# A change to a kernel

A Trainium2 kernel in raw Bass. Each change is traced through the code before it is run; then its result is given, and at the end why.

## The inputs

The reference program's inputs, by name, type and shape:

~~~text
x: float32 [50000, 128]
src: int32 [25000]
dst: int32 [25000]
edge_attr_128: float32 [25000, 128]
edge_attr_16: float32 [25000, 16]
edge_attr_4: float32 [25000, 4]
edge_type_5: int32 [25000]
node_vec1: float32 [50000, 1]
L0_gnn_W: float32 [4, 128, 128]
L0_gnn_We: float32 [4, 128, 128]
L0_gnn_att_src: float32 [4, 128]
L0_gnn_att_dst: float32 [4, 128]
L0_gnn_att_edge: float32 [4, 128]
L0_gnn_bias: float32 [4, 128]
L0_gnn_ln_gamma: float32 [4, 128]
L0_gnn_ln_beta: float32 [4, 128]
L1_gnn_relvecs: float32 [3, 5, 128]
L1_gnn_lin_w: float32 [3, 128, 128]
L1_gnn_lin_b: float32 [3, 128]
L1_gnn_ln_w: float32 [3, 128]
L1_gnn_ln_b: float32 [3, 128]
L2_gnn_Ws0: float32 [128, 128]
L2_gnn_Wn0: float32 [128, 128]
L2_gnn_b0: float32 [128]
L2_gnn_Ws1: float32 [128, 128]
L2_gnn_Wn1: float32 [128, 128]
L2_gnn_b1: float32 [128]
L2_gnn_Ws2: float32 [128, 128]
L2_gnn_Wn2: float32 [128, 128]
L2_gnn_b2: float32 [128]
L3_gnn_W_sc0: float32 [32, 32]
L3_gnn_W_sc1: float32 [32, 32]
L3_gnn_W_l10: float32 [32, 32]
L3_gnn_W_l11: float32 [32, 32]
L3_gnn_W_mlp1: float32 [16, 64]
L3_gnn_W_mlp2: float32 [64, 128]
L3_gnn_W_l2a: float32 [32, 32]
L3_gnn_W_l2b: float32 [32, 32]
L3_gnn_W_l2c: float32 [32, 32]
L3_gnn_W_l2d: float32 [32, 32]
L3_gnn_A0: float32 [32, 1]
L3_gnn_A1: float32 [32, 1]
~~~

## The kernel

This version passes the check below. Parts that the changes do not touch are left out, as marked.

~~~python
from contextlib import ExitStack
import concourse.bass as bass
from concourse import mybir
F32 = mybir.dt.float32
U8 = mybir.dt.uint8
I32 = mybir.dt.int32
U32 = mybir.dt.uint32
ALU = mybir.AluOpType
ACT = mybir.ActivationFunctionType
AX_X = mybir.AxisListType.X
P = 128
D = 128
KT = 4
BLOCK = P * KT
# ... lines 15 to 19 left out
TW = 132
T0W = 136
ONE, AS, AD, MAP = 128, 129, 130, 132
XB, NA = T0W, T0W + D
REC = 32
R_DST, R_SRC, R_TYPE, R_SH, R_LEN, R_TE = 0, 1, 2, 4, 8, 24
# ... lines 26 to 32 stand in the diff
    def mark(self, ins):
        self.k += 1
        ins.then_inc(self.sem, 1)
        return self.k
    def need(self, k):
        self.eng.wait_ge(self.sem, self.base + k)
    def run(self, ins):
        self.need(self.mark(ins))
    def close(self):
        assert self.k <= self.per, self.k
        if self.k < self.per:
            self.eng.sem_inc(self.sem, self.per - self.k)
class Block:
    def __init__(self, n, i, m):
        self.n, self.i, self.m, self.s2, self.s4, self.t4 = n, i, m, m % 2, m % 4, i + m // 4
class Pass:
# ... lines 49 to 56 left out
    def sb(self, name, shape, dt=F32):
        return self.ctx.enter_context(self.nc.sbuf_tensor(f"{self.name}_{name}", shape, dt))
    def ps(self, name, banks=1):
        return self.ctx.enter_context(self.nc.psum_tensor(f"{self.name}_{name}", [P, 512] if banks == 1 else [P, banks, 512], F32))
    def sem(self, name):
        self.owned.append(self.nc.alloc_semaphore(f"{self.name}_{name}"))
        return self.owned[-1]
    def sems(self, name, n):
        return [self.sem(f"{name}{k}") for k in range(n)]
    def block(self):
        return self.ctx.enter_context(self.nc.Block())
def spread(ap, n):
    return ap.unsqueeze(1).to_broadcast([ap.shape[0], n, ap.shape[1]])
def fan(ap, n):
    return ap.unsqueeze(2).to_broadcast([ap.shape[0], ap.shape[1], n])
def backward(ap):
    (ps, pn), (fs, fn) = ap.ap
    return bass.AP(ap.tensor, ap.offset + fs * (fn - 1), [[ps, pn], [-fs, fn]])
def done(eng, sem, b, back=0):
    if not isinstance(b.n, int) or b.n >= back:
        eng.wait_ge(sem, b.n + (1 - back))
def landed(eng, sems, b, back=0, each=16):
    if not isinstance(b.n, int) or b.n >= back:
        eng.wait_ge(sems[b.s4], (b.t4 + (1 if back == 0 else 0)) * each)
# ... lines 81 to 85 left out
def times(eng, steps, n, loop=True):
# ... lines 87 to 104 left out
class Kernel:
# ... lines 106 to 108 left out
        self.G = C // KT
# ... lines 110 to 112 left out
        self.KG = self.G
        self.HALF = K // 2
        self.ND = K * P
        assert self.HALF <= P and K % 2 == 0 and self.NBLK % 2 == 0
    def dram(self, name, shape, dt=F32):
        return self.nc.dram_tensor(name, shape, dt, kind="Internal").ap()
    def dense_at(self, ap, n, f0=0, f1=None):
        v = ap[0:self.NP, f0:f1 if f1 else ap.shape[1]]
        return v.rearrange("(b p k) d -> b p k d", p=P, k=KT)[bass.ds(n, 1)].rearrange("b p k d -> (b p) k d")
    def slot_at(self, ap, base, n, f1=None):
        v = ap[base:base + self.ND, 0:f1 if f1 else ap.shape[1]]
        return v.rearrange("(b p k) d -> b p k d", p=P, k=KT)[bass.ds(n, 1)].rearrange("b p k d -> (b p) k d")
    def build(self):
        nc, C, K, NP, ND, HALF, KG = self.nc, self.C, self.K, self.NP, self.ND, self.HALF, self.KG
        self.rec_s = self.dram("records", (1 + ND + 1, REC))
        self.rec_d = self.rec_s[1:1 + ND]
        self.same_d = self.dram("same_as_before", (ND,), U8)
        self.ic_d = self.dram("slot_shares", (ND,))
        self.terms_d = self.dram("logit_terms_of_edges", (2, 4, P, K))
        self.t0w = self.dram("gat_rows0", (NP, 2 * T0W))
        self.t0 = self.t0w[:, 0:T0W]
        self.d0 = self.dram("gat_slots0", (ND, D))
        self.tab = [None] + [self.dram(f"gat_rows{l}", (NP + ND, TW)) for l in range(1, 4)]
# ... lines 136 to 142 stand in the diff
        self.hTs = [self.dram(f"sage_slots_t{l}", (KG, P, BLOCK)) for l in range(3)]
        self.based = self.dram("base_slots", (ND, D))
        self.f = self.dram("features", (NP + ND, D))
        with ExitStack() as ctx:
            def keep(name, shape, dt=F32):
                return ctx.enter_context(nc.sbuf_tensor(name, shape, dt))
# ... lines 149 to 161 left out
            with ExitStack() as gat:
# ... lines 163 to 170 left out
                self.Wg = gat.enter_context(nc.sbuf_tensor("Wg", [P, 4, TW], F32))
                self.cg = gat.enter_context(nc.sbuf_tensor("cg", [P, 4, TW], F32))
# ... lines 173 to 182 left out
                self.H = gat.enter_context(nc.sbuf_tensor("H", [P, K, T0W], F32))
                self.lt = gat.enter_context(nc.sbuf_tensor("logit_terms", [P, 2, K], F32))
                self.pw = gat.enter_context(nc.sbuf_tensor("pw", [P, K], F32))
                self.pl = gat.enter_context(nc.sbuf_tensor("pl", [P, K], F32))
                self.te2 = gat.enter_context(nc.sbuf_tensor("te2", [P, K], F32))
                first = 0
                for l in range(4):
# ... lines 190 to 192 left out
                        self.plain_rows(l, first, (self.NBLK - first) // (4 - l))
                        first += (self.NBLK - first) // (4 - l)
                    with ExitStack() as marks:
                        self.same = marks.enter_context(nc.sbuf_tensor(f"same_run{l}", [P, ND], U8))
                        self.soft(l)
# ... lines 198 to 204 stand in the diff
            for l in range(3):
                self.run(f"s{l}", lambda q: SageSlots(self, q, l))
            self.run("tp", lambda q: PathSlots(self, q))
    def plain_rows(self, l, lo, n):
        with Pass(self.nc, f"p{l}") as q:
# ... lines 210 to 215 left out
        block = q.block()
        @block.sync
        def _(sp):
            times(sp, [x for s in streams for x in s.sync(sp)], self.KG)
            for s in streams:
                s.stores_landed(sp)
        @block.gpsimd
        def _(pool):
            for s in streams:
                s.gpsimd(pool)
        @block.tensor
        def _(pe):
            times(pe, [x for s in streams for x in s.tensor(pe)], self.KG)
            for s in streams:
                s.last_tensor(pe)
        @block.scalar
        def _(act):
            times(act, [x for s in streams for x in s.scalar(act)], self.KG)
        @block.vector
        def _(v):
            times(v, [x for s in streams for x in s.vector(v)], self.KG)
            for s in streams:
                s.last_vector(v)
    def records(self):
        a, C, G, K, NP, rec_s, ident = self.a, self.C, self.G, self.K, self.NP, self.rec_s, self.ident
        ND = self.ND
        NJ = NP // P
        with Pass(self.nc, "rec") as q:
            rec = q.sb("rec", [P, C, REC])
# ... lines 245 to 257 left out
            wld, ld, eld = q.sem("weights_in"), q.sem("loaded"), q.sems("edges_in", 4)
            idr, wt, wtk, vm, vk = (q.sem(n) for n in ("ident_ready", "we_turned", "we_kept", "vte_made", "vte_kept"))
            tr, tk, dm, dk = (q.sem(n) for n in ("edges_turned", "edges_kept", "dots_made", "dots_kept"))
# ... lines 261 to 264 left out
            def _(sp):
# ... lines 266 to 271 left out
                def load(b):
                    done(sp, tr, b, 4)
                    sp.dma_start(ea[:, b.s4, :, :], e_v[bass.ds(b.n, 1)].rearrange("g p k d -> (g p) k d")).then_inc(eld[b.s4], 16)
# ... lines 275 to 293 left out
            def _(pool):
                pool.memset(ident[:, :], 0.0).then_inc(idr, 1)
                pool.wait_ge(idr, 1)
                pool.affine_select(out=ident[:, :], in_=ident[:, :], compare_op=ALU.not_equal, fill=1.0,
                                   base=0, pattern=[[-1, P]], channel_multiplier=1).then_inc(idr, 1)
# ... lines 299 to 304 left out
            def _(pe):
# ... lines 306 to 315 left out
                def turn(b):
                    landed(pe, eld, b)
                    done(pe, tk, b, 2)
                    for k in range(KT):
                        mm = pe.transpose(psE[b.s2][:, k * P:(k + 1) * P], ea[:, b.s4, k, :], ident[:, :])
                    mm.then_inc(tr, 1)
                def dots(b):
# ... lines 323 to 355 left out
    def order(self):
        a, C, G, ident, rec_d = self.a, self.C, self.G, self.ident, self.rec_d
        moved = self.dram("records_moved", (C * P, REC))
        with Pass(self.nc, "order") as q:
# ... lines 360 to 372 left out
            before = q.sb("before", [P, BLOCK])
            hit = q.sb("hit", [P, 2, BLOCK])
            got = q.sb("got", [P, 1])
            rec = q.sb("rec", [P, REC])
# ... lines 377 to 379 left out
            row_in, row_used, ch, ixr, rec_in, put, gate, mvd, num, vgate = (q.sem(n) for n in ("row_in", "row_used", "steps", "index_ready", "record_in",
# ... lines 381 to 419 left out
            def _(pe):
                pe.wait_ge(on, 1)
                pe.wait_ge(dr, 1)
                pe.matmul(pd[0:1, 0:1], drops[:, :], ones[:, :], start=True, stop=True).then_inc(dm, 1)
# ... lines 424 to 466 left out
    def graph(self):
        K, KG, HALF, ND, ident, rec_s = self.K, self.KG, self.HALF, self.ND, self.ident, self.rec_s
        RW = P + 2
# ... lines 470 to 472 left out
            before = q.sb("before", [HALF, 2, P], U8)
# ... lines 474 to 487 left out
            pr, pc = q.ps("rows", 4), q.ps("cols")
# ... lines 489 to 623 left out
        a, ident, Wg, cg = self.a, self.ident, self.Wg, self.cg
# ... lines 625 to 661 left out
            def _(act):
                act.wait_ge(tr, 1)
                act.activation(WT[:, :, :].rearrange("p l d -> p (l d)"), pt[:, :], ACT.Copy).then_inc(tk, 1)
# ... lines 665 to 689 left out
        a, K, NP, NBLK, ident = self.a, self.K, self.NP, self.NBLK, self.ident
# ... lines 691 to 699 left out
            tr, tk, mm_, om, xm, ir = (q.sem(n) for n in ("turned", "turned_kept", "product_made", "result_ready", "x_ready", "index_ready"))
# ... lines 701 to 704 left out
                def load(b):
                    landed(sp, xstored, b, 4)
                    sp.dma_start(x[:, b.s4, :, 0:D], self.dense_at(a["x"], b.n)).then_inc(xin[b.s4], 16)
                def store(b):
                    done(sp, om, b)
                    sp.sem_inc(gate, 1)
                    sp.dma_start(self.dense_at(self.t0w, b.n, 0, TW), res[:, b.s4]).then_inc(stored[b.s4], 16)
# ... lines 712 to 733 left out
                def turn(b):
                    landed(pe, xin, b)
                    done(pe, tk, b, 2)
                    for k in range(KT):
                        mm = pe.transpose(pT[b.s2][:, k * P:(k + 1) * P], x[:, b.s4, k, 0:D], ident[:, :])
                    mm.then_inc(tr, 1)
# ... lines 740 to 747 left out
            def _(act):
                def keep(b):
                    done(act, tr, b)
                    done(act, mm_, b, 2)
                    act.activation(xT[:, b.s2, :], pT[b.s2][:, :], ACT.Copy).then_inc(tk, 1)
                times(act, [(keep, 0)], NBLK)
# ... lines 754 to 773 left out
        gr, va, bs, ag, s2, rr2, gate, nb, nm = (q.sem(n) for n in ("gamma_done", "x_added", "stats_made", "aggregated", "deviation2_ready",
                                                                 "scale2_ready", "gate", "shift_ready", "normed"))
        return e, xin, gr, va, bs, ag, s2, rr2, gate, nb, nm
    def end_steps(self, parts, y_of, rr, y_ready, r_ready, x_at, stored, gamma_row):
        e, xin, gr, va, bs, ag, s2, rr2, gate, nb, nm = parts
# ... lines 779 to 846 left out
        K, HALF, ident, H = self.K, self.HALF, self.ident, self.H
# ... lines 848 to 866 left out
            def _(sp):
                sp.dma_start(self.same[:, :], self.same_d.partition_broadcast(P)).then_inc(held, 16)
                sp.wait_ge(held, 16)
# ... lines 870 to 958 left out
            def _(act):
                act.wait_ge(dn, 1)
                act.activation(self.pw[:, :], self.pw[:, :], ACT.Exp)
                act.activation(self.pl[:, :], self.pl[:, :], ACT.Exp).then_inc(ex, 1)
    def slots(self, l):
        K, KG, NP, ND, ident, H = self.K, self.KG, self.NP, self.ND, self.ident, self.H
        end = l == 3
        with Pass(self.nc, f"d{l}") as q:
            hs = q.sb("hs", [P, 4, KT, D])
# ... lines 968 to 985 left out
                wm, rsc, om, ac = (q.sem(n) for n in ("product_made", "scaled", "result_ready", "heads_kept"))
# ... lines 987 to 990 left out
                def load(b):
                    done(sp, um, b, 4)
                    sp.dma_start(hs[:, b.s4], self.slot_at(here, base, b.n, D)).then_inc(hin[b.s4], 16)
                def store(b):
                    if end:
                        done(sp, nm, b)
                        sp.dma_start(self.slot_at(self.n0, NP, b.n), e_out[:, b.s4]).then_inc(stored[b.s4], 16)
                    else:
                        done(sp, om, b)
                        sp.dma_start(self.slot_at(self.tab[l + 1], NP, b.n), res[:, b.s4]).then_inc(stored[b.s4], 16)
# ... lines 1001 to 1005 left out
                def turn(b):
                    done(pe, um, b)
                    done(pe, scn, b, 2)
                    for k in range(KT):
                        mm = pe.transpose(pT[b.s2][:, k * P:(k + 1) * P], u[:, b.s4, k, :], ident[:, :])
                    mm.then_inc(tr, 1)
# ... lines 1012 to 1023 left out
                def rows(b):
                    done(pe, scn, b)
                    done(pe, gr, b, 2)
                    for k in range(KT):
                        mm = pe.transpose(pY[b.s2][:, k * P:(k + 1) * P], yT[:, b.s4, k * P:(k + 1) * P], ident[:, :])
                    mm.then_inc(yr, 1)
# ... lines 1030 to 1059 left out
            def _(v):
# ... lines 1061 to 1067 left out
                def run_sums(b):
# ... lines 1069 to 1079 left out
                def scale(b):
# ... lines 1081 to 1095 left out
        self.sb = keep("sage_b", [P, 3])
        self.Wl = keep("Wl", [P, 2 * D])
        self.nak = keep("nak", [P, self.NBLK * KT])
    def plain_constants(self):
        a, ND, nc, ident = self.a, self.ND, self.nc, self.ident
        with Pass(nc, "plain") as q:
# ... lines 1102 to 1108 left out
            ld, ch, vr, sr, tr, st_ = (q.sem(n) for n in ("loaded", "steps", "variance_ready", "deviation_ready", "rows_ready", "stored"))
# ... lines 1110 to 1130 left out
            def _(act):
                act.wait_ge(vr, 1)
                act.activation(rs[:, 0, :], mv[:, :, 1], ACT.Sqrt, bias=self.eps_c[:, 0:1]).then_inc(sr, 1)
# ... lines 1134 to 1173 left out
    def constants(self):
        a, K, NP, ND, nc, keep = self.a, self.K, self.NP, self.ND, self.nc, self.keep
# ... lines 1176 to 1178 left out
        self.Wo = keep("Wo", [P, 2, D + 1])
        self.nakD, self.kk = keep("nakD", [P, K]), keep("kk", [P, K])
        self.idx2 = keep("idx2", [P, K], U32)
        with Pass(nc, "const") as q:
# ... lines 1183 to 1193 left out
            def _(sp):
# ... lines 1195 to 1202 left out
                sp.dma_start(self.Wo[:, :, :], a["L3_out"]).then_inc(ld, 16)
# ... lines 1204 to 1206 left out
            def _(pool):
                pool.iota(pn[:, 0:1], [[1, 1]], base=ND, channel_multiplier=1, allow_small_or_imprecise_dtypes=True)
                pool.iota(pn[:, 1:2], [[1, 1]], base=ND, channel_multiplier=1, allow_small_or_imprecise_dtypes=True).then_inc(ir, 1)
            @block.vector
            def _(v):
# ... lines 1212 to 1229 left out
                    st.run(v.tensor_tensor(w[:, :, :], w[:, :, :], centre(w[:, :, :], m[:, o:o + 3]), ALU.add))
                v.tensor_copy(self.bb2[:, :], bb[:, 2, :])
                st.run(v.tensor_scalar(self.Wo[:, :, :], self.Wo[:, :, :], 1.0 / 8 / 4 / 8, None, ALU.mult))
                st.run(v.tensor_scalar(self.Wo[0:MUL, 1, :], self.Wo[0:MUL, 1, :], 3.0 ** -0.5, None, ALU.mult))
                st.run(v.tensor_tensor(self.Wo[:, :, 0:D], self.Wo[:, :, 0:D], centre(self.Wo[:, :, 0:D], m[:, 9:11]), ALU.add))
# ... lines 1235 to 1320 stand in the diff
    def stores_landed(self, sp):
        pass
    def gpsimd(self, pool):
        pass
    def tensor(self, pe):
# ... lines 1326 to 1334 left out
def all_landed(eng, sems, n):
    r = len(sems)
    for j in range(r):
        eng.wait_ge(sems[j], len(range(j, n, r)) * 16)
# ... lines 1339 to 1341 left out
class RelSlots(Stream):
    def __init__(self, kn, q, l):
        self.kn, self.l, self.last = kn, l, l == 2
        self.G = q.sb("G", [P, 4, KT, D])
        self.oh = q.sb("oh", [8, 4, BLOCK])
        self.mT = q.sb("mT", [P, 2, BLOCK])
        self.agT = q.sb("agT", [P, 4, BLOCK])
# ... lines 1349 to 1353 left out
        self.pw = [q.ps(f"w{j}") for j in range(2)]
        self.gin, self.ohin, self.pin = (q.sems(n, 4) for n in ("rows_in", "kinds_in", "before_in"))
        if l < 2:
            self.stored, self.ystored = q.sems("stored", 4), q.sems("y_stored", 4)
        (self.mtm, self.mtk, self.scn, self.wm, self.scd, self.pb, self.ym, self.sq, self.sdm, self.rrd) = (
            q.sem(n) for n in ("messages_made", "messages_kept", "summed", "product_made", "means_ready", "bias_added", "mixed",
                               "squares_made", "deviation_ready", "scale_ready"))
        if self.last:
# ... lines 1362 to 1369 left out
            self.tstored, self.rstored = q.sems("turned_stored", 4), q.sems("rows_stored", 4)
# ... lines 1371 to 1375 left out
    def sync(self, sp):
        kn, l = self.kn, self.l
        def load(b):
            done(sp, self.mtm, b, 4)
            sp.dma_start(self.oh[:, b.s4, :], kn.oh_d[:, bass.ds(b.n * BLOCK, BLOCK)]).then_inc(self.ohin[b.s4], 16)
# ... lines 1381 to 1389 left out
        def store(b):
            done(sp, self.um, b)
            sp.dma_start(kn.slot_at(kn.rt[l + 1], 0, b.n), self.u[:, b.s4]).then_inc(self.stored[b.s4], 16)
# ... lines 1393 to 1405 left out
        kn, l = self.kn, self.l
# ... lines 1407 to 1415 left out
    def tensor(self, pe):
        kn, l = self.kn, self.l
        def messages(b):
# ... lines 1419 to 1426 left out
        def product(b):
# ... lines 1428 to 1432 left out
        def turn(b):
            done(pe, self.nm, b)
            done(pe, self.ntk, b, 1)
            for k in range(KT):
                mm = pe.transpose(self.pn[:, k * P:(k + 1) * P], self.nrm[:, b.s4, k, :], kn.ident[:, :])
            mm.then_inc(self.ntr, 1)
        def rows(b):
            done(pe, self.ntk, b)
            done(pe, self.rk, b, 1)
            for k in range(KT):
                mm = pe.matmul(self.pr[:, k * P:(k + 1) * P], self.nT[:, b.s2, k * P:(k + 1) * P], kn.Wn[:, 0, :], start=True, stop=True)
            mm.then_inc(self.rm, 1)
        return [(product, 3)] + ([(turn, 9), (rows, 10)] if self.last else []) + [(messages, 1)]
    def scalar(self, act):
        kn, l = self.kn, self.l
# ... lines 1448 to 1462 left out
        def square(b):
# ... lines 1464 to 1469 left out
        def deviation(b):
# ... lines 1471 to 1473 left out
        def norm(b):
            done(act, self.ntr, b, 4)
            self.e["norm"](act)(b)
        def keep_turned(b):
            done(act, self.ntr, b)
            done(act, self.rm, b, 2)
            if not isinstance(b.n, int) or b.n >= 2:
                act.wait_ge(self.tstored[(b.m + 2) % 4], (b.i + (b.m - 2) // 4 + 1) * 16)
            act.activation(self.nT[:, b.s2, :], self.pn[:, :], ACT.Copy).then_inc(self.ntk, 1)
# ... lines 1483 to 1489 left out
    def vector(self, v):
        kn, l = self.kn, self.l
        def run_sums(b):
# ... lines 1493 to 1499 left out
        def mix(b):
            done(v, self.scd, b)
            if l:
                done(v, self.pb, b)
            v.tensor_tensor(self.y[:, b.s4], self.y[:, b.s4], self.prev[:, b.s4] if l else spread(kn.br[:, 0, :], KT), ALU.add).then_inc(self.ym, 1)
        def scale(b):
# ... lines 1506 to 1508 left out
        def norm(b):
# ... lines 1510 to 1529 left out
class SageSlots(Stream):
    def __init__(self, kn, q, l):
        self.kn, self.l, self.last = kn, l, l == 2
        self.G = q.sb("G", [P, 4, KT, D])
        self.hT = q.sb("hT", [P, 4, BLOCK])
        self.R = R = 2 if self.last else 4
        self.agT = q.sb("agT", [P, R, BLOCK])
# ... lines 1537 to 1541 left out
        self.gin, self.hin, self.stored, self.tstored = (q.sems(n, 4) for n in ("rows_in", "own_in", "stored", "turned_stored"))
        self.shin = None if l else q.sems("shares_in", 4)
        (self.tr, self.scn, self.shr, self.ownm, self.zm, self.tk, self.rm, self.rk) = (
            q.sem(n) for n in ("turned", "summed", "means_ready", "own_made", "mixed", "result_kept", "rows_made", "rows_kept"))
# ... lines 1546 to 1549 left out
            self.base = q.sb("base", [P, 2, KT, D])
# ... lines 1551 to 1558 left out
    def sync(self, sp):
        kn, l = self.kn, self.l
        def load(b):
            done(sp, self.ownm, b, 4)
            sp.dma_start(self.hT[:, b.s4, :], kn.hTs[l][bass.ds(b.n, 1)].rearrange("b p n -> (b p) n")).then_inc(self.hin[b.s4], 16)
# ... lines 1564 to 1573 left out
        def store(b):
            done(sp, self.rk, b)
            sp.dma_start(kn.slot_at(kn.f if self.last else kn.st[l + 1], kn.NP, b.n), self.res[:, b.s4]).then_inc(self.stored[b.s4], 16)
# ... lines 1577 to 1585 left out
        kn = self.kn
# ... lines 1587 to 1594 left out
    def tensor(self, pe):
        kn, l = self.kn, self.l
        def turn(b):
            landed(pe, self.gin, b, 0, 16 * KT)
            done(pe, self.scn, b, 2)
            for k in range(KT):
                mm = pe.transpose(self.pt[b.s2][:, k * P:(k + 1) * P], self.G[:, b.s4, k, :], kn.ident[:, :])
            mm.then_inc(self.tr, 1)
# ... lines 1603 to 1606 left out
        def rows(b):
# ... lines 1608 to 1634 left out
    def scalar(self, act):
        kn, l = self.kn, self.l
# ... lines 1637 to 1649 left out
        def square(b):
# ... lines 1651 to 1653 left out
        def deviation(b):
# ... lines 1655 to 1674 left out
    def vector(self, v):
        kn, l = self.kn, self.l
        def run_sums(b):
# ... lines 1678 to 1680 left out
            run_scan(v, kn, b, self.agT[:, b.m % self.R, :], self.agT[:, (b.m - 1) % self.R, BLOCK - 1:BLOCK], self.pt[b.s2][:, :]).then_inc(self.scn, 1)
        def means(b):
# ... lines 1683 to 1686 left out
            v.tensor_tensor(self.sT[:, b.s4, :], self.agT[:, b.m % self.R, :], kn.shareb[:, bass.ds(b.n * BLOCK, BLOCK)], ALU.mult).then_inc(self.shr, 1)
# ... lines 1688 to 1695 left out
        def scale(b):
            done(v, self.sdm, b)
            done(v, self.nzk, b, 4)
            v.reciprocal(self.rr[:, b.s4, :], self.sd[:, b.s4, :]).then_inc(self.rrd, 1)
        def attr(b):
# ... lines 1701 to 1703 left out
            v.tensor_tensor(self.na[:, b.s4, :], self.rr[:, b.s4, :], kn.nakD[:, bass.ds(b.n * KT, KT)], ALU.mult).then_inc(self.nar, 1)
        def base(b):
# ... lines 1706 to 1711 left out
                last = v.scalar_tensor_tensor(self.base[:, b.s2, k, :], self.pr[:, 0, k * D:(k + 1) * D], self.na[:, b.s4, k:k + 1], self.nz[:, b.s2, k, :], ALU.mult, ALU.add)
            last.then_inc(self.bm, 1)
        if self.last:
            return [(base, 6), (scale, 5), (run_sums, 2), (attr, 5), (add_own, 3), (means, 2), (add_n1, 3)]
        return [(run_sums, 2), (add_own, 3), (means, 2)]
class PathSlots(Stream):
# ... lines 1718 to 1725 stand in the diff
        self.al = q.sb("al", [P, 2, KT])
        self.v = q.sb("v", [P, 4, KT, D])
# ... lines 1728 to 1753 stand in the diff
                c = g * KT + k
                pool.indirect_dma_start(kn.out, bass.IndirectOffsetOnAxis(kn.put_i[:, c:c + 1], 0), self.v[:, g % 4, k, :], None,
                                        bounds_check=bound_o, oob_is_err=False).then_inc(self.stored[g % 4], 16)
        for g in range(kn.KG):
            if g >= 4:
                pool.wait_ge(self.mm, g - 3)
            for k in range(KT):
                c = g * KT + k
                pool.indirect_dma_start(self.G[:, g % 4, k, :], None, kn.f, bass.IndirectOffsetOnAxis(kn.idx[:, c:c + 1], 0),
                                        bounds_check=bound, oob_is_err=False).then_inc(self.gin[g % 4], 16)
            if g >= LATE:
                place(g - LATE)
        for g in range(kn.KG - LATE, kn.KG):
            place(g)
        for j in range(4):
# ... lines 1769 to 1774 stand in the diff
            for h in range(2):
                for k in range(KT):
                    mm = pe.transpose(self.pt[:, h, k * P:(k + 1) * P], self.msg[:, b.s2, k, h, :], kn.ident[:, :])
# ... lines 1778 to 1792 stand in the diff
            done(act, self.sq, b, 1)
            for k in range(KT):
                last = act.activation(self.junk[:, k, :], self.v[:, b.s4, k, :], ACT.Square, scale=D ** -0.5, accum_out=self.ss[:, b.s4, k:k + 1])
            last.then_inc(self.sq, 1)
        def deviation(b):
# ... lines 1798 to 1821 stand in the diff
            done(v, self.wm, b, 2)
            for h in range(2):
                last = run_scan(v, kn, b, self.agT[:, b.s2, h, :], self.agT[:, (b.m - 1) % 2, h, BLOCK - 1:BLOCK], self.pt[:, h, :])
            last.then_inc(self.scn, 1)
# ... lines 1826 to 1840 stand in the diff
            done(v, self.sdm, b)
            v.reciprocal(self.rr[:, b.s4, :], self.sd[:, b.s4, :]).then_inc(self.rrd, 1)
# ... lines 1843 to 1849 stand in the diff
        HALF, K = kn.HALF, kn.K
        self.lt = q.sb("fill", [HALF, 2, 2, P])
        self.ends = q.sb("ends", [HALF, 2])
        self.crow = q.sb("crow", [1, K + 1])
        self.ccol = q.sb("ccol", [HALF, 2])
        self.adm, self.erow = kn.pw, kn.te2
        self.terms, self.tin = kn.lt if l else q.sb("terms", [P, 2, K]), q.sem("terms_in")
        self.ch, self.turned = q.sem("fill_steps"), q.sem("fill_turned")
# ... lines 1858 to 1860 left out
    def tensor(self, pe):
        kn, HALF, ident, pA, pB = self.kn, self.kn.HALF, self.kn.ident, self.pA, self.pB
# ... lines 1863 to 1865 left out
        mm.then_inc(self.turned, 1)
# ... lines 1867 to 1869 left out
        mm.then_inc(self.turned, 1)
# ... lines 1871 to 1873 left out
        mm.then_inc(self.turned, 1)
# ... lines 1875 to 1877 left out
        mm.then_inc(self.turned, 1)
        pe.wait_ge(self.ch, 10)
    def vector(self, v):
        kn, K, HALF, pA, pB = self.kn, self.kn.K, self.kn.HALF, self.pA, self.pB
# ... lines 1882 to 1885 left out
        v.wait_ge(self.turned, 1)
# ... lines 1887 to 1889 left out
        v.wait_ge(self.turned, 2)
# ... lines 1891 to 1893 left out
        v.wait_ge(self.turned, 3)
# ... lines 1895 to 1897 left out
        v.wait_ge(self.turned, 4)
# ... lines 1899 to 1905 left out
def gather_rows(kn, pool, got, table, index, rows, width, before=()):
# ... lines 1907 to 1919 left out
        self.kn = kn
# ... lines 1921 to 1925 left out
        kn, dg = self.kn, self.dg
# ... lines 1927 to 1935 left out
        kn = self.kn
# ... lines 1937 to 1959 left out
        self.kn, self.l = kn, l
# ... lines 1961 to 1966 left out
        kn = self.kn
# ... lines 1968 to 1976 left out
class PlainLayers(Stream):
    GAP = 2
    WORK = ((3, 4), (2, 2), (1, 0))
    def __init__(self, kn, q):
        self.kn = kn
# ... lines 1982 to 1989 left out
        self.stored = {l: q.sems(f"stored{l}_", 4) for l in (1, 2, 3)}
        self.tr, self.tk, self.pm, self.om, self.sq, self.sm, self.sdm, self.rrd = (
            {l: q.sem(f"{n}{l}") for l in (1, 2, 3)} for n in ("turned", "turned_kept", "product_made", "result_ready", "squares_made", "sums_ready",
                                                               "deviation_ready", "scale_ready"))
# ... lines 1994 to 2003 left out
    def bank_free(self, pe, sems, b, j):
        turn, e = b.n + self.WORK[j][1], j - 2
# ... lines 2006 to 2023 left out
    def sync(self, sp):
        kn = self.kn
        def load(b):
            done(sp, self.sq[1], b, 4)
            done(sp, self.tr[1], b, 4)
            sp.dma_start(self.hx[:, b.s4], kn.dense_at(kn.t0w, b.n, 0, D)).then_inc(self.hin[b.s4], 16)
        def store(b, l, j):
            done(sp, self.om[l], b)
            sp.dma_start(kn.dense_at(kn.tab[l], b.n), self.res[l][:, b.s4]).then_inc(self.stored[l][b.s4], 16)
# ... lines 2033 to 2036 left out
    def tensor(self, pe):
        kn = self.kn
        def turn(b, l, j):
            self.ready(pe, b, l)
            self.bank_free(pe, self.tk, b, j)
            for k in range(KT):
                mm = pe.transpose(self.pT[self.bank(b, j)][:, k * P:(k + 1) * P], self.rows_of(b, l)[:, k, :], kn.ident[:, :])
            mm.then_inc(self.tr[l], 1)
# ... lines 2045 to 2051 left out
        turns, products = self.each(turn), self.each(product, 1)
        return [s for pair in zip(products, turns) for s in pair] + self.ends()
    def scalar(self, act):
        kn = self.kn
# ... lines 2056 to 2077 left out
        kn = self.kn
# ... lines 2079 to 2102 left out
        self.kn, self.lo, self.n = kn, lo, n
# ... lines 2104 to 2109 left out
        self.base, self.f = t("base", 4), t("f", 2)
# ... lines 2111 to 2113 left out
        self.pt, self.ph, self.pr, self.pz, self.pzr, self.p1, self.p2, self.pS = (q.ps(f"pl_p_{name}") for name in ("t", "h", "r", "z", "zr", "1", "2", "S"))
# ... lines 2115 to 2117 left out
        self.gate = q.sem("pl_gate")
# ... lines 2119 to 2130 left out
    def rows(self, ap, b, f0=0, f1=None):
        return self.kn.dense_at(ap, b.n + self.lo, f0, f1)
# ... lines 2133 to 2136 left out
        kn = self.kn
        def load(b):
            done(sp, self.on_added_x, b, 4)
            sp.dma_start(self.hx[:, b.s4], self.rows(kn.tab[3], b, 0, D)).then_inc(self.hin[b.s4], 16)
# ... lines 2141 to 2163 left out
        kn = self.kn
# ... lines 2165 to 2168 left out
        def turn(b):
            done(pe, self.on_n1, b)
            done(pe, self.rows_kept[0], b, 1)
            for k in range(KT):
                mm = pe.transpose(self.pt[:, k * P:(k + 1) * P], self.u[:, b.s2, k, :], kn.ident[:, :])
            mm.then_inc(self.on_turned, 1)
# ... lines 2175 to 2202 left out
        def products(b):
            done(pe, self.on_z_kept, b)
            done(pe, self.on_based, b, 1)
            done(pe, self.on_features, b, 1)
            for k in range(KT):
                zT, o = self.zT[:, 0, k * P:(k + 1) * P], slice(k * D, (k + 1) * D)
                pe.matmul(self.p2[:, o], zT, kn.Wl[:, D:2 * D], start=True, stop=True)
                pe.matmul(self.p1[:, o], zT, kn.Wl[:, 0:D], start=True, stop=True)
                mm = pe.matmul(self.pzr[:, o], zT, kn.ident[:, :], start=True, stop=True)
            mm.then_inc(self.on_products, 1)
        return [(s, lag + 2, self.n) for s, lag in ((last, 6), (rows2, 6), (turn, 4), (rows1, 5), (hidden2, 5), (sums_z, 6), (products, 6), (rows0, 4), (hidden1, 4))]
    def scalar(self, act):
        kn, eps = self.kn, self.kn.eps_c[:, 0:1]
# ... lines 2216 to 2292 left out
        kn = self.kn
# ... lines 2294 to 2388 left out
def kernel(**inputs):
# ... lines 2390 to 2395 left out
    C = -(-E // BLOCK) * KT
    NP = -(-N // BLOCK) * BLOCK
# ... lines 2398 to 2401 left out
    def rows(v, n):
        w = _np.zeros((n,) + v.shape[1:], v.dtype)
        w[:v.shape[0]] = v
        return w
# ... lines 2406 to 2438 left out
    for h, (s, v, al) in enumerate((("W_l2a", "W_l2d", "A0"), ("W_l2b", "W_l2c", "A1"))):
# ... lines 2440 to 2457 left out
~~~

## The check

Each version is built for the chip and then run in the instruction-level simulator with its race detector on. The run must end, and the outputs must be finite and agree with the reference within bounds. A version can fail by a data race, a semaphore race, a deadlock, NaN or inf, wrong values, a read of memory that it has not written, or a refusal by the build. The simulator fills memory that was never written with NaN and refuses most reads of bytes that still belong to an earlier tile.

## Change 1, to the kernel above

~~~diff
--- before.py
+++ after.py
@@ -26,7 +26,6 @@
 MUL = 32
 PEEL = 10
 RING = 8
-EW = 320
 class Chain:
     def __init__(self, eng, sem, i, per):
         self.eng, self.sem, self.base, self.per, self.k = eng, sem, i * per, per, 0
@@ -136,7 +135,6 @@
         self.xd = self.dram("x_slots", (ND, D))
         self.n0 = self.dram("n0_rows", (NP + ND, D))
         self.oh_d = self.dram("kinds", (8, ND))
-        self.we_d = self.dram("edge_weights", (ND, EW))
         self.rt = [None] + [self.dram(f"rel_rows{l}", (ND + P, D)) for l in (1, 2)]
         self.ry = [self.dram(f"rel_y{l}", (ND, D)) for l in (0, 1)]
         self.st = [self.dram(f"sage_rows{l}", (NP + ND, D)) for l in range(3)]
@@ -198,7 +196,6 @@
                         self.slots(l)
             self.same = keep("same_run", [P, ND], U8)
             self.constants()
-            self.mlp()
             for l in range(3):
                 self.run(f"r{l}", lambda q: RelSlots(self, q, l))
             self.shareb = keep("share_rows", [P, ND])
@@ -1235,86 +1232,6 @@
                 for l in range(2):
                     v.tensor_scalar(self.nbb[:, l, :], bb[:, l, :], -1.0, None, ALU.mult)
                     st.run(v.tensor_tensor(self.relv[:, l + 1, :], self.relv[:, l + 1, :], bb8[:, l, :], ALU.add))
-    def mlp(self):
-        a, KG, ident = self.a, self.KG, self.ident
-        with Pass(self.nc, "mlp") as q:
-            le = q.sb("le", [P, 4, KT, 16])
-            sh = q.sb("sh", [P, 4, KT, 4])
-            lT = q.sb("lT", [KT * 16, 2, P])
-            hs = q.sb("hs", [64, 2, KT * P])
-            U = q.sb("U", [P, 4, KT, EW])
-            W1 = q.sb("W1", [KT * 16, KT, 64])
-            W2 = q.sb("W2", [64, 192])
-            pl_, ph = [q.ps(f"l{j}") for j in range(2)], [q.ps(f"h{j}") for j in range(2)]
-            pw = [q.ps(f"w{j}", 2) for j in range(2)]
-            cst, lin_, stored = q.sem("constants"), q.sems("edges_in", 4), q.sems("stored", 4)
-            gate, tr, tk, hm, hk, wm, um = (q.sem(n) for n in ("gate", "turned", "turned_kept", "hidden_made", "hidden_kept", "weights_made", "result_ready"))
-            block = q.block()
-            def rows(n, f0, f1):
-                return self.rec_d.rearrange("(b k e) w -> b e k w", k=KT, e=P)[bass.ds(n, 1)].rearrange("b e k w -> (b e) k w")[:, :, f0:f1]
-            @block.sync
-            def _(sp):
-                sp.dma_start(W1[:, :, :], a["L3_gnn_W_mlp1"]).then_inc(cst, 16)
-                sp.dma_start(W2[:, :], a["L3_gnn_W_mlp2"]).then_inc(cst, 16)
-                def load(b):
-                    done(sp, tr, b, 4)
-                    done(sp, um, b, 4)
-                    sp.dma_start(le[:, b.s4], rows(b.n, R_LEN, R_LEN + 16)).then_inc(lin_[b.s4], 16)
-                    sp.dma_start(sh[:, b.s4], rows(b.n, R_SH, R_SH + 4)).then_inc(lin_[b.s4], 16)
-                def store(b):
-                    done(sp, um, b)
-                    sp.dma_start(self.slot_at(self.we_d, 0, b.n), U[:, b.s4]).then_inc(stored[b.s4], 16)
-                times(sp, [(load, 0), (store, 4)], KG)
-                for j in range(4):
-                    sp.wait_ge(stored[j], len(range(j, KG, 4)) * 16)
-            @block.tensor
-            def _(pe):
-                pe.wait_ge(cst, 32)
-                def turn(b):
-                    landed(pe, lin_, b, 0, 32)
-                    done(pe, tk, b, 2)
-                    pe.sem_inc(gate, 1)
-                    pe.transpose(pl_[b.s2][0:KT * 16, 0:P], le[:, b.s4].rearrange("p k w -> p (k w)"), ident[:, :]).then_inc(tr, 1)
-                def hidden(b):
-                    done(pe, tk, b)
-                    done(pe, hk, b, 2)
-                    pe.sem_inc(gate, 1)
-                    for k in range(KT):
-                        mm = pe.matmul(ph[b.s2][0:64, k * P:(k + 1) * P], W1[:, k, :], lT[:, b.s2, :], start=True, stop=True)
-                    mm.then_inc(hm, 1)
-                def weights(b):
-                    done(pe, hk, b)
-                    done(pe, um, b, 2)
-                    for k in range(KT):
-                        mm = pe.matmul(pw[b.s2][:, k // 2, (k % 2) * 192:(k % 2 + 1) * 192], hs[:, b.s2, k * P:(k + 1) * P], W2[:, :], start=True, stop=True)
-                    mm.then_inc(wm, 1)
-                times(pe, [(turn, 0), (hidden, 1), (weights, 2)], KG)
-            @block.scalar
-            def _(act):
-                def keep_turned(b):
-                    done(act, tr, b)
-                    done(act, hm, b, 2)
-                    act.activation(lT[:, b.s2, :], pl_[b.s2][0:KT * 16, 0:P], ACT.Copy).then_inc(tk, 1)
-                def keep_hidden(b):
-                    done(act, hm, b)
-                    done(act, wm, b, 2)
-                    act.activation(hs[:, b.s2, :], ph[b.s2][0:64, :], ACT.Silu, scale=0.25).then_inc(hk, 1)
-                times(act, [(keep_turned, 0), (keep_hidden, 1)], KG)
-            @block.vector
-            def _(v):
-                def mix(b):
-                    done(v, wm, b)
-                    landed(v, lin_, b, 0, 32)
-                    landed(v, stored, b, 4)
-                    for h in range(2):
-                        w = pw[b.s2][:, h, 0:384].rearrange("p (k w) -> p k w", k=2)
-                        v.tensor_tensor(U[:, b.s4, 2 * h:2 * h + 2, 0:D], w[:, :, 0:D], fan(sh[:, b.s4, 2 * h:2 * h + 2, 0], D), ALU.mult)
-                        for k in range(2):
-                            for o, c in ((D, D), (D + 96, D + MUL)):
-                                last = v.tensor_tensor(U[:, b.s4, 2 * h + k, o:o + 96].rearrange("p (u m) -> p u m", m=3), fan(w[:, k, c:c + MUL], 3),
-                                                       spread(sh[:, b.s4, 2 * h + k, 1:4], MUL), ALU.mult)
-                    last.then_inc(um, 1)
-                times(v, [(mix, 2)], KG)
 class Stream:
     def sync(self, sp):
         return []
@@ -1718,8 +1635,13 @@
     def __init__(self, kn, q):
         self.kn = kn
         self.G = q.sb("G", [P, 4, KT, D])
-        self.U = q.sb("U", [P, 2, KT, EW])
-        self.t3 = q.sb("t3", [P, 1, KT, 96])
+        self.rec = q.sb("rec", [P, 4, KT, REC])
+        self.lT = q.sb("lT", [KT * REC, 2, P])
+        self.hs = q.sb("hs", [64, 2, BLOCK])
+        self.U = q.sb("U", [P, 2, KT, D])
+        self.w = q.sb("ws", [P, 2, KT, 2 * MUL])
+        self.W1, self.W2 = q.sb("W1", [KT * REC, KT, 64]), q.sb("W2", [64, D + 2 * MUL])
+        self.t3, self.dot, self.g0 = q.sb("t3", [P, KT, 96]), q.sb("dot", [P, KT, MUL]), q.sb("g0", [P, KT, MUL])
         self.msg = q.sb("msg", [P, 2, KT, 2, D])
         self.agT = q.sb("agT", [P, 2, 2, BLOCK])
         self.base = q.sb("base", [P, 2, KT, D])
@@ -1728,26 +1650,34 @@
         self.junk = q.sb("junk", [P, KT, D])
         self.ss, self.sd, self.rr = (q.sb(n, [P, 4, KT]) for n in ("ss", "sd", "rr"))
         self.pt = q.ps("t", 2)
-        self.pw = [q.ps(f"w{j}", 2) for j in range(2)]
+        self.pw = q.ps("w", 2)
+        self.pl, self.ph, self.pu = q.ps("l"), q.ps("h"), q.ps("u", 2)
         self.gin, self.stored = q.sems("rows_in", 4), q.sems("placed", 4)
-        self.uin, self.bin_ = q.sems("weights_in", 2), q.sems("base_in", 2)
-        (self.a1, self.mm, self.tr, self.scn, self.wm, self.alm, self.vm, self.sq, self.sdm, self.rrd, self.om) = (
-            q.sem(n) for n in ("dots_ready", "messages_ready", "turned", "summed", "product_made", "alpha_ready",
+        self.zeroed, self.cst, self.lin, self.bin_ = q.sem("weights_zeroed"), q.sem("constants"), q.sems("records_in", 4), q.sems("base_in", 2)
+        (self.lr, self.lk, self.hm, self.hk, self.um, self.uk) = (
+            q.sem(n) for n in ("lengths_turned", "lengths_kept", "hidden_made", "hidden_kept", "weights_made", "weights_kept"))
+        (self.a1, self.a2, self.a3, self.mm, self.tr, self.scn, self.wm, self.alm, self.vm, self.sq, self.sdm, self.rrd, self.om) = (
+            q.sem(n) for n in ("products_ready", "scalars_ready", "dots_ready", "messages_ready", "turned", "summed", "product_made", "alpha_ready",
                                "mixed", "squares_made", "deviation_ready", "scale_ready", "result_ready"))
     def sync(self, sp):
         kn = self.kn
+        sp.wait_ge(self.zeroed, 1)
+        for k in range(KT):
+            sp.dma_start(self.W1[k * REC + R_LEN:k * REC + R_LEN + 16, k, :], kn.a["L3_gnn_W_mlp1"][16 * k:16 * k + 16, k, :]).then_inc(self.cst, 16)
+        sp.dma_start(self.W2[:, :], kn.a["L3_gnn_W_mlp2"]).then_inc(self.cst, 16)
         def load(b):
-            done(sp, self.mm, b, 2)
-            sp.dma_start(self.U[:, b.s2], kn.slot_at(kn.we_d, 0, b.n)).then_inc(self.uin[b.s2], 16)
+            done(sp, self.mm, b, 4)
+            rows = kn.rec_d.rearrange("(b k e) w -> b e k w", k=KT, e=P)[bass.ds(b.n, 1)].rearrange("b e k w -> (b e) k w")
+            sp.dma_start(self.rec[:, b.s4], rows).then_inc(self.lin[b.s4], 16)
         def load_base(b):
             done(sp, self.vm, b, 2)
             sp.dma_start(self.base[:, b.s2], kn.slot_at(kn.based, 0, b.n)).then_inc(self.bin_[b.s2], 16)
-        return [(load, 0), (load_base, 4)]
+        return [(load, 0), (load_base, 7)]
     def gpsimd(self, pool):
         kn = self.kn
         bound = pool.to_reg(kn.NP + kn.ND - 1)
         bound_o = pool.to_reg(kn.NP - 1)
-        LATE = 8
+        LATE = 11
         def place(g):
             pool.wait_ge(self.om, g + 1)
             for k in range(KT):
@@ -1769,6 +1699,23 @@
             pool.wait_ge(self.stored[j], len(range(j, kn.KG, 4)) * 16 * KT)
     def tensor(self, pe):
         kn = self.kn
+        pe.wait_ge(self.cst, 16 * (KT + 1))
+        def turn_lengths(b):
+            landed(pe, self.lin, b)
+            done(pe, self.lk, b, 1)
+            pe.transpose(self.pl[:, 0:P], self.rec[:, b.s4].rearrange("p k w -> p (k w)"), kn.ident[:, :]).then_inc(self.lr, 1)
+        def hidden(b):
+            done(pe, self.lk, b)
+            done(pe, self.hk, b, 1)
+            for k in range(KT):
+                mm = pe.matmul(self.ph[0:64, k * P:(k + 1) * P], self.W1[:, k, :], self.lT[:, b.s2, :], start=True, stop=True)
+            mm.then_inc(self.hm, 1)
+        def weights(b):
+            done(pe, self.hk, b)
+            done(pe, self.uk, b, 1)
+            for k in range(KT):
+                mm = pe.matmul(self.pu[:, k // 2, (k % 2) * 192:(k % 2 + 1) * 192], self.hs[:, b.s2, k * P:(k + 1) * P], self.W2[:, :], start=True, stop=True)
+            mm.then_inc(self.um, 1)
         def turn(b):
             done(pe, self.mm, b)
             done(pe, self.scn, b, 1)
@@ -1778,15 +1725,31 @@
             mm.then_inc(self.tr, 1)
         def product(b):
             done(pe, self.scn, b)
-            done(pe, self.vm, b, 2)
+            done(pe, self.vm, b, 1)
             for k in range(KT):
                 for h in range(2):
-                    mm = pe.matmul(self.pw[b.s2][:, k // 2, (k % 2) * (D + 1):(k % 2 + 1) * (D + 1)], self.agT[:, b.s2, h, k * P:(k + 1) * P], kn.Wo[:, h, :],
+                    mm = pe.matmul(self.pw[:, k // 2, (k % 2) * (D + 1):(k % 2 + 1) * (D + 1)], self.agT[:, b.s2, h, k * P:(k + 1) * P], kn.Wo[:, h, :],
                                    start=(h == 0), stop=(h == 1))
             mm.then_inc(self.wm, 1)
-        return [(product, 4), (turn, 2)]
+        return [(product, 7), (turn_lengths, 1), (hidden, 2), (weights, 3), (turn, 5)]
     def scalar(self, act):
         kn = self.kn
+        def keep_lengths(b):
+            done(act, self.lr, b)
+            done(act, self.hm, b, 2)
+            act.activation(self.lT[:, b.s2, :], self.pl[:, 0:P], ACT.Copy).then_inc(self.lk, 1)
+        def keep_hidden(b):
+            done(act, self.hm, b)
+            done(act, self.um, b, 2)
+            act.activation(self.hs[:, b.s2, :], self.ph[0:64, :], ACT.Silu, scale=0.25).then_inc(self.hk, 1)
+        def keep_weights(b):
+            done(act, self.um, b)
+            done(act, self.mm, b, 2)
+            for k in range(KT):
+                act.activation(self.U[:, b.s2, k, :], self.pu[:, k // 2, (k % 2) * 192:(k % 2) * 192 + D], ACT.Copy, scale=self.rec[:, b.s4, k, R_SH:R_SH + 1])
+            for h in range(2):
+                last = act.activation(self.w[:, b.s2, 2 * h:2 * h + 2, :], self.pu[:, h, 0:384].rearrange("p (k w) -> p k w", k=2)[:, :, D:192], ACT.Copy)
+            last.then_inc(self.uk, 1)
         def square(b):
             done(act, self.vm, b)
             done(act, self.sdm, b, 4)
@@ -1798,24 +1761,31 @@
             done(act, self.sq, b)
             done(act, self.rrd, b, 4)
             act.activation(self.sd[:, b.s4, :], self.ss[:, b.s4, :], ACT.Sqrt, bias=kn.eps_c[:, 0:1]).then_inc(self.sdm, 1)
-        return [(deviation, 7), (square, 6)]
+        return [(keep_lengths, 1), (keep_hidden, 2), (keep_weights, 3), (square, 8), (deviation, 9)]
     def vector(self, v):
         kn = self.kn
-        def here(sems, b):
-            v.wait_ge(sems[b.s2], (b.i * 2 + b.m // 2 + 1) * 16)
+        v.memset(self.W1[:, :, :], 0.0).then_inc(self.zeroed, 1)
+        def products(b):
+            landed(v, self.gin, b, 0, 16 * KT)
+            done(v, self.uk, b)
+            done(v, self.a3, b, 1)
+            sh = self.rec[:, b.s4, :, R_SH + 1:R_SH + 4].unsqueeze(2).to_broadcast([P, KT, MUL, 3])
+            v.tensor_tensor(self.t3[:, :, :].rearrange("p k (u m) -> p k u m", m=3), self.G[:, b.s4, :, MUL:].rearrange("p k (u m) -> p k u m", m=3), sh, ALU.mult).then_inc(self.a1, 1)
+        def scalars(b):
+            done(v, self.mm, b, 1)
+            v.tensor_tensor(self.g0[:, :, :], self.G[:, b.s4, :, 0:MUL], self.w[:, b.s2, :, MUL:2 * MUL], ALU.mult).then_inc(self.a2, 1)
         def dots(b):
-            landed(v, self.gin, b, 0, 16 * KT)
-            here(self.uin, b)
+            done(v, self.a1, b)
             done(v, self.mm, b, 1)
-            v.tensor_tensor(self.t3[:, 0], self.G[:, b.s4, :, MUL:], self.U[:, b.s2, :, D:D + 96], ALU.mult).then_inc(self.a1, 1)
+            v.tensor_reduce(self.dot[:, :, :], self.t3[:, :, :].rearrange("p k (u m) -> p k u m", m=3), AX_X, ALU.add).then_inc(self.a3, 1)
         def messages(b):
             done(v, self.tr, b, 2)
-            v.tensor_tensor(self.msg[:, b.s2, :, 0, :], self.G[:, b.s4], self.U[:, b.s2, :, 0:D], ALU.mult)
-            for k in range(KT):
-                v.tensor_tensor(self.msg[:, b.s2, k, 1, MUL:].rearrange("p (u m) -> p u m", m=3), fan(self.G[:, b.s4, k, 0:MUL], 3),
-                                self.U[:, b.s2, k, D + 96:EW].rearrange("p (u m) -> p u m", m=3), ALU.mult)
-            done(v, self.a1, b)
-            v.tensor_reduce(self.msg[:, b.s2, :, 1, 0:MUL], self.t3[:, 0].rearrange("p k (u m) -> p k u m", m=3), AX_X, ALU.add).then_inc(self.mm, 1)
+            v.tensor_tensor(self.msg[:, b.s2, :, 0, :], self.G[:, b.s4], self.U[:, b.s2], ALU.mult)
+            done(v, self.a2, b)
+            sh = self.rec[:, b.s4, :, R_SH + 1:R_SH + 4].unsqueeze(2).to_broadcast([P, KT, MUL, 3])
+            v.tensor_tensor(self.msg[:, b.s2, :, 1, MUL:].rearrange("p k (u m) -> p k u m", m=3), self.g0[:, :, :].unsqueeze(3).to_broadcast([P, KT, MUL, 3]), sh, ALU.mult)
+            done(v, self.a3, b)
+            v.tensor_tensor(self.msg[:, b.s2, :, 1, 0:MUL], self.dot[:, :, :], self.w[:, b.s2, :, 0:MUL], ALU.mult).then_inc(self.mm, 1)
         def run_sums(b):
             done(v, self.tr, b)
             done(v, self.scn, b, 1)
@@ -1826,15 +1796,15 @@
         def alpha(b):
             done(v, self.wm, b)
             done(v, self.vm, b, 2)
-            v.tensor_tensor(self.al[:, b.s2, :].rearrange("p (h k) -> p h k", h=2), self.pw[b.s2][:, :, D:2 * (D + 1):D + 1],
+            v.tensor_tensor(self.al[:, b.s2, :].rearrange("p (h k) -> p h k", h=2), self.pw[:, :, D:2 * (D + 1):D + 1],
                             kn.kk[:, bass.ds(b.n * KT, KT)].rearrange("p (h k) -> p h k", h=2), ALU.mult).then_inc(self.alm, 1)
         def mix(b):
             done(v, self.alm, b)
-            here(self.bin_, b)
+            v.wait_ge(self.bin_[b.s2], (b.i * 2 + b.m // 2 + 1) * 16)
             done(v, self.sq, b, 4)
             landed(v, self.stored, b, 4, 16 * KT)
             for k in range(KT):
-                last = v.scalar_tensor_tensor(self.v[:, b.s4, k, :], self.pw[b.s2][:, k // 2, (k % 2) * (D + 1):(k % 2) * (D + 1) + D], self.al[:, b.s2, k:k + 1],
+                last = v.scalar_tensor_tensor(self.v[:, b.s4, k, :], self.pw[:, k // 2, (k % 2) * (D + 1):(k % 2) * (D + 1) + D], self.al[:, b.s2, k:k + 1],
                                               self.base[:, b.s2, k, :], ALU.mult, ALU.add)
             last.then_inc(self.vm, 1)
         def scale(b):
@@ -1843,7 +1813,7 @@
         def norm(b):
             done(v, self.rrd, b)
             v.tensor_tensor(self.v[:, b.s4], self.v[:, b.s4], fan(self.rr[:, b.s4, :], D), ALU.mult).then_inc(self.om, 1)
-        return [(alpha, 5), (scale, 7), (run_sums, 3), (mix, 5), (norm, 7), (dots, 1), (messages, 1)]
+        return [(scale, 9), (run_sums, 6), (alpha, 7), (mix, 7), (norm, 9), (products, 4), (scalars, 4), (dots, 4), (messages, 4)]
 class Logits:
     def __init__(self, kn, q, l, banks=None):
         self.kn, self.l = kn, l
~~~

### Trace

1. Diff, in order.
   - `EW` removed.
   - DRAM `we_d` removed.
   - The call to `self.mlp()` and its body are removed.
   - `PathSlots` gets `rec` (4 slots), `lT`, `hs`, `U`, `w`, `W1`, `W2`, `t3`, `dot`, `g0`.
   - PSUM: `pw` shrinks to one pair; `pl`, `ph`, `pu` are new.
   - New semaphores: `zeroed`, `cst`, `lin`, `lr`, `lk`, `hm`, `hk`, `um`, `uk`, `a2`, `a3`.
   - `sync`: loads constants and records; `load` waits with back 4; `load_base` goes from lag 4 to 7.
   - `gpsimd`: `LATE` goes from 8 to 11.
   - `tensor`: three steps are added, with `turn` at 5 and `product` at 7.
   - `scalar`: three steps are added.
   - `vector`: memset; `products`, `scalars`, `dots`, `messages` at lag 4; `run_sums` 6, `alpha` and `mix` 7, `scale` and `norm` 9.

2. PSUM space. `pt` 2, `pw` 2, `pl` 1, `ph` 1 and `pu` 2 come to 8 banks, which is all eight. Each product fits a bank: `pu` uses 384 fp32 of 512, and `pw` uses 2*(D+1) = 258. The bank count holds. SBUF: per partition `U` goes from 2*4*320*4 = 10240 B to 4096 B, and `t3` stays at 1536 B. New are `rec` 2048, `lT` 1024, `hs` 4096, `w` 2048, `W1` 1024, `W2` 768, `dot` 512 and `g0` 512. Growth is about 5.8 KB; the total cannot be formed.

3. Constants. Vector's memset increments `zeroed`, sync waits for 1, then four DMAs write rows k*32+8 to k*32+23 of plane k of `W1`. With `W2`, that is five DMAs or 80, and `pe.wait_ge(self.cst, 16 * (KT + 1))` is 80. The sources `[16*k:16*k+16, k, :]` are the diagonal blocks of the 64-row weight. The transposed record puts word 8+j of sub-block k on partition 32k+8+j, matching `W1`. Ordering and layout both agree.

4. Are all 32 record words finite? The old `mlp` read only words 4..7 and 8..23. Now a transpose reads all 32, and zero rows of `W1` multiply the others, so a NaN there would spread. The lines that fill `rec` in `records` are left out, so this remains open.

5. Operand legality. GpSimd gets no PSUM operand. `keep_weights` reads `pu` on ScalarE with a [P,1] scale from SBUF, and the scale multiplies before Copy, as the Trainium skill's "ScalarE: Activation LUTs" gives `func(scale * in + bias)`. Vector's new ops have both inputs in SBUF from partition 0, so no quadrant mismatch arises. Nothing illegal appears here.

6. Values. The old first head was w[0:D]*sh0*G; `U` now holds w*sh0. The old dots summed G[MUL:]*w*sh over m. The new code sums G*sh, then multiplies by `w[..., 0:MUL]`, which is pu columns 128..159, the old c = D. The vector part takes columns 160..191, the old c = D+MUL. The algebra matches up to rounding.

7. Reuse of new buffers.
   - `lT` slot b%2 is rewritten after hm of b-2.
   - `hs` is rewritten after um of b-2.
   - `U` and `w` are rewritten after mm of b-2.
   - `pl`, `ph` and `pu` are each gated by back 1 on lk, hk and uk.
   - `t3` is gated by a3 of b-1; `dot` and `g0` by mm of b-1.
   - `rec` slot b%4 is overwritten after mm of b-4. Its turn, scaling and products all lie on the chain lr, lk, hm, hk, um, uk, a1, a3 that precedes that mm.

   The read guards are complete; whether they can all be met is a separate matter.

8. Single `pw`. `product(b)` waits for vm of b-1. At tick t, product(t-7) needs mix(t-8), which vector runs at tick t-1. This dependence points backwards in ticks, so it is satisfiable.

9. PE and ACT around the tick. At tick T, turn_lengths(T-1) needs load(T-1) and lk of T-2; hidden(T-2) needs lk of T-2; weights(T-3) needs hk of T-3. Each comes from tick T-1. ACT's keep_weights(T-3) needs um from PE at tick T and mm of T-5 from vector at tick T-1. Products(T-4) on vector needs uk from tick T-1. These steps progress.

10. Can sync progress? `times` is left out. The lists are unsorted (`scale` 9, `run_sums` 6, `alpha` 7), so steps are taken in list order at each tick, step s acting on block t-lag. Ticks by number:
    - Sync tick 0 to 6: load(t) only. Load(4) waits `mm >= 1`, from messages(0) at vector tick 4. Load(5) and load(6) wait for 2 and 3, from messages(1) and (2) at ticks 5 and 6.
    - Sync tick 7: load(7) does `done(sp, self.mm, b, 4)`, so `mm >= 4`, then load_base(0).
    - Vector tick 7: scale inactive, run_sums(1), alpha(0), mix(0), then messages(3).

    `mm` reaches 4 only through messages(3), at vector tick 7 after mix(0). But mix(0) first runs `v.wait_ge(self.bin_[b.s2], (b.i * 2 + b.m // 2 + 1) * 16)`, which is `bin_[0] >= 16`. The only increment of `bin_[0]` up to then is load_base(0), which sync issues behind load(7). Sync waits for vector, and vector waits for sync.

11. Could load_base(0) come earlier? `[(load, 0), (load_base, 7)]` puts load first, and a wait holds the engine's own stream, so the DMA behind it is not issued. In the old version load(t) needed messages(t-2), run at vector tick t-1, and load_base(t-4) preceded mix at lag 5. The slack there was real; moving mix only two ticks while messages moved three removed it.

12. Same test on Pool. Gather g waits `mm >= g-3`, then place(g-11) follows. mix(4) waits place(0), issued after gather 11, which needs `mm >= 8`, i.e. messages(7). Vector runs messages(7) at tick 11, after mix(4), also tick 11. That is a second cycle with the same shape, needing `mix` before `messages` in the vector list, which the printed list gives. It lies later than the tick 7 one.

13. Does block 7 exist? The passing Pool code runs `range(kn.KG - LATE, kn.KG)` with `LATE` 8 and places every row from 0, so KG is at least 8 and load(7) is issued.

14. Weighing. The cycle between load(7) and mix(0) involves only waits printed in the diff, and is met on every schedule if steps run in list order. The Pool cycle is a second one. The unknown record words (NaN) are only possible, though the block 0 outputs would meet them earlier in time. The forecast is that the run stops with sync waiting on `mm` and vector on `bin_[0]`. The remaining doubt is the unseen body of `times`.

Verdict before the run: it deadlocks (chance of passing: 7 in 100).

### Result

The version deadlocked.

~~~text
DeadlockException: Deadlock detected!
simulate(): machine quiescent with 41 timeline(s) still parked — deadlock:
  core 0 I-34396: parked on SemWait { wait: SyncWait { sync_type: semaphore, id: 125, ant_name: Some("tp_messages_ready"), wait_mode: sem_ge_imm, wait_value: Some(4), wait_reg: None }, receive_overhead_ns: 0 }
  core 0 I-34558: parked on SemWait { wait: SyncWait { sync_type: semaphore, id: 125, ant_name: Some("tp_messages_ready"), wait_mode: sem_ge_imm, wait_value: Some(4), wait_reg: None }, receive_overhead_ns: 8 }
  core 0 I-35143: parked on SemWait { wait: SyncWait { sync_type: semaphore, id: 130, ant_name: Some("tp_mixed"), wait_mode: sem_ge_imm, wait_value: Some(1), wait_reg: None }, receive_overhead_ns: 29 }
  core 0 I-35722: parked on SemWait { wait: SyncWait { sync_type: semaphore, id: 116, ant_name: Some("tp_lengths_turned"), wait_mode: sem_ge_imm, wait_value: Some(8), wait_reg: None }, receive_overhead_ns: 4 }
[cut]
~~~

## Trying a fix

Steps 10 and 11 found it: two waits on `tp_messages_ready` for 4 fit load(7) and gather 7; `tp_mixed` 1 fits product(1), and `tp_lengths_turned` 8 block 7. The vector line is cut. `load_base` must precede that load; step 12's Pool cycle needs a smaller `LATE`.

~~~diff
--- before.py
+++ after.py
@@ -1673,10 +1673,10 @@
             done(sp, self.vm, b, 2)
             sp.dma_start(self.base[:, b.s2], kn.slot_at(kn.based, 0, b.n)).then_inc(self.bin_[b.s2], 16)
-        return [(load, 0), (load_base, 7)]
+        return [(load, 0), (load_base, 6)]
     def gpsimd(self, pool):
         kn = self.kn
         bound = pool.to_reg(kn.NP + kn.ND - 1)
         bound_o = pool.to_reg(kn.NP - 1)
-        LATE = 11
+        LATE = 8
         def place(g):
             pool.wait_ge(self.om, g + 1)
~~~

At lag 6, load_base(0) follows load(6), which needs only messages(2), one tick before mix(0). With `LATE` 8, place(0) follows gather 8, which needs messages(4), before mix(4); its own wait, norm(0), needs no later gather. No count or space changes. The unprinted record words may still bring NaN, and the longer lags meet the unprinted `times`; both weigh less than the two closed cycles. Chance of passing: 80 in 100.

The patched version passed the check.

The run confirms that the two edits together end the deadlock; neither was run alone, and the patched version was not run on a chip. Lag 6 cures the fault. "must precede" and "needs a smaller `LATE`" are too strong: by the code, the four steps from `(products, 4)` to `(messages, 4)`, listed together before `(mix, 7)`, would open both cycles too. `messages` alone could not move ahead, since it waits on `a2` and `a3`, which `scalars` and `dots` raise. `LATE = 8` takes back that line of the change; by the code 10 would do, if `KG` is at least 10.

## Why change 1 failed

The rule comes from the code: each stream runs in order and stops at an unmet `wait_ge`, so whatever meets a wait must not stand behind a wait that needs the waiter. No increment can arrive, so a chip would hang too (not run). Before the change, one tick of lead on each side protected these lines: `messages` for `load`, `load_base` for `mix`.

The trace in hindsight. The forecast was right, and step 10 decided it by the real cause. Step 11 is false in part: "moving mix only two ticks while messages moved three removed it" leaves out `load_base`, which moved from 4 to 7 while `mix` moved from 5 to 7, so its one-tick lead fell to zero. `load` lost its own tick because `messages` moved by 3 and the window by 2.

Step 12's second cycle is real by the code only if `KG` is at least 12, since with fewer blocks no gather 11 stands before `place(0)`; step 12 left that condition out, and the cycle was not reached. The patched version lacks it: `messages(4)`, which gather 8 needs, comes at tick 8, and `mix(4)` at tick 11.

Step 10 took list order from the left-out `times`, and the parked waits fit it. Step 4 rested on left-out lines; the patched version leaves that transpose and the filling of `rec` as they were and passed, so in the simulator the doubt closes.

To carry over. When the lags of a software pipeline are changed, lay out one tick for each engine in list order and check every wait against the tick that meets it. Where streams wait on each other in a ring and the ticks of lead add up to zero, compare the order inside the tick.
